# Hand-over of the projected q, k and v from ScalarE to VectorE in the multi-query attention stage: order of the ScalarE copies and the semaphores around them

A Trainium2 kernel in raw Bass, reviewed for correctness before it was run.

## The reference

~~~python
import numpy as np
import jax
import jax.numpy as jnp
def _softmax(x, axis=-1):
    return jax.nn.softmax(x, axis=axis)
def _gelu(x):
    return jax.nn.gelu(x, approximate=True)
def _silu(x):
    return jax.nn.silu(x)
def _sigmoid(x):
    return jax.nn.sigmoid(x)
def _layernorm(x, axis=-1, eps=1e-05):
    m = jnp.mean(x, axis=axis, keepdims=True)
    v = jnp.var(x, axis=axis, keepdims=True)
    return (x - m) / jnp.sqrt(v + eps)
def _scatter_add(tgt, idx, src, axis=0):
    return tgt.at[idx].add(src)
def _segment_sum(src, seg, n):
    return jax.ops.segment_sum(src, seg, n)
kernel_name = 'mk_sandwich_d1_jaxref_r8_35064e'
def setup_inputs(seed: int=0):
    np.random.seed(seed)
    _w = jnp.asarray
    def _L0_attn_setup():
        import jax, jax.numpy as jnp
        import numpy as np
        D_MODEL = 128
        NUM_HEADS = 16
        HEAD_DIM = D_MODEL // NUM_HEADS
        key = jax.random.key(seed)
        ks = jax.random.split(key, 9)
        B, S = (4, 256)
        s = 1.0 / np.sqrt(D_MODEL)
        return {'x': jax.random.normal(ks[0], (B, S, D_MODEL), dtype=jnp.float32), 'Wq': jax.random.normal(ks[1], (D_MODEL, D_MODEL), dtype=jnp.float32) * s, 'bq': jnp.zeros((D_MODEL,), dtype=jnp.float32), 'Wk': jax.random.normal(ks[2], (D_MODEL, HEAD_DIM), dtype=jnp.float32) * s, 'bk': jnp.zeros((HEAD_DIM,), dtype=jnp.float32), 'Wv': jax.random.normal(ks[3], (D_MODEL, HEAD_DIM), dtype=jnp.float32) * s, 'bv': jnp.zeros((HEAD_DIM,), dtype=jnp.float32), 'Wo': jax.random.normal(ks[4], (D_MODEL, D_MODEL), dtype=jnp.float32) * s, 'bo': jnp.zeros((D_MODEL,), dtype=jnp.float32)}
    _L0_attn_in = _L0_attn_setup()
    def _L0_ffn_setup():
        import jax, jax.numpy as jnp
        import numpy as np
        DIM = 128
        DEPTH = 6
        HEADS = 16
        DIM_HEAD = 64
        WINDOW = 32
        INNER = HEADS * DIM_HEAD
        DIM_INNER = int(DIM * 4 * 2 / 3)
        QK_SCALE = 8.0
        def shift_tokens(t):
            a, s = jnp.split(t, 2, -1)
            s = jnp.pad(s, ((0, 0), (1, 0), (0, 0)))[:, :-1]
            return jnp.concatenate([a, s], -1)
        def l2norm(t):
            return t / jnp.maximum(jnp.linalg.norm(t, axis=-1, keepdims=True), 1e-12)
        def rotate_half(x):
            x1, x2 = jnp.split(x, 2, -1)
            return jnp.concatenate([-x2, x1], -1)
        def rotary_tables(n):
            half = jnp.arange(0, DIM_HEAD, 2, dtype=jnp.float32)
            inv_freq = 1.0 / 10000.0 ** (half / DIM_HEAD)
            t = jnp.arange(n, dtype=jnp.float32)
            freqs = t[:, None] * inv_freq[None, :]
            freqs = jnp.concatenate([freqs, freqs], -1)
            base_scale = (half + 0.4 * DIM_HEAD) / (1.4 * DIM_HEAD)
            power = (t - n // 2) / (WINDOW // 2)
            scale = base_scale[None, :] ** power[:, None]
            scale = jnp.concatenate([scale, scale], -1)
            return (freqs, scale)
        def local_attention(q, k, v):
            b, h, n, d = q.shape
            w = WINDOW
            nw = n // w
            bq = q.reshape(b, h, nw, w, d)
            bk = k.reshape(b, h, nw, w, d)
            bv = v.reshape(b, h, nw, w, d)
            def look(t):
                p = jnp.pad(t, ((0, 0), (0, 0), (1, 0), (0, 0), (0, 0)))
                return jnp.concatenate([p[:, :, :nw], p[:, :, 1:]], axis=3)
            bk2, bv2 = (look(bk), look(bv))
            seq = jnp.arange(n).reshape(nw, w)
            seq_p = jnp.pad(seq, ((1, 0), (0, 0)), constant_values=-1)
            jt = jnp.concatenate([seq_p[:nw], seq_p[1:]], axis=1)
            it = seq[:, :, None]
            jb = jt[:, None, :]
            mask = (it < jb) | (it > jb + w) | (jb == -1)
            sim = jnp.einsum('bhwie,bhwje->bhwij', bq, bk2) * QK_SCALE
            sim = jnp.where(mask, -jnp.finfo(sim.dtype).max, sim)
            attn = jax.nn.softmax(sim, -1)
            out = jnp.einsum('bhwij,bhwje->bhwie', attn, bv2)
            return out.reshape(b, h, n, d)
        def attn_layer(x, Wqkv, qs, ksc, Wo):
            b, n, _ = x.shape
            qkv = x @ Wqkv
            q, k, v = jnp.split(qkv, 3, -1)
            sh = lambda t: t.reshape(b, n, HEADS, DIM_HEAD).transpose(0, 2, 1, 3)
            q, k, v = (sh(q), sh(k), sh(v))
            q = l2norm(q) * qs
            k = l2norm(k) * ksc
            freqs, scale = rotary_tables(n)
            cos, sin = (jnp.cos(freqs), jnp.sin(freqs))
            q = q * cos * scale + rotate_half(q) * sin * scale
            inv = 1.0 / scale
            k = k * cos * inv + rotate_half(k) * sin * inv
            out = local_attention(q, k, v)
            out = out.transpose(0, 2, 1, 3).reshape(b, n, INNER)
            return out @ Wo
        def ffn_layer(x, g, bln, W1, b1, W2, b2):
            mu = x.mean(-1, keepdims=True)
            var = ((x - mu) ** 2).mean(-1, keepdims=True)
            xn = (x - mu) / jnp.sqrt(var + 1e-05) * g + bln
            hg = xn @ W1 + b1
            a, gate = jnp.split(hg, 2, -1)
            return a * jax.nn.gelu(gate, approximate=False) @ W2 + b2
        key = jax.random.key(seed)
        ks = jax.random.split(key, 8)
        B, N = (2, 256)
        init = lambda k, shape: jax.random.normal(k, shape, jnp.float32) * 0.02
        return {'x': jax.random.normal(ks[0], (B, N, DIM), jnp.float32), 'Wqkv': init(ks[1], (DEPTH, DIM, 3 * INNER)), 'q_scale': jnp.ones((DEPTH, DIM_HEAD), jnp.float32), 'k_scale': jnp.ones((DEPTH, DIM_HEAD), jnp.float32), 'Wo': init(ks[2], (DEPTH, INNER, DIM)), 'ln_g': jnp.ones((DEPTH, DIM), jnp.float32), 'ln_b': jnp.zeros((DEPTH, DIM), jnp.float32), 'W1': init(ks[3], (DEPTH, DIM, 2 * DIM_INNER)), 'b1': jnp.zeros((DEPTH, 2 * DIM_INNER), jnp.float32), 'W2': init(ks[4], (DEPTH, DIM_INNER, DIM)), 'b2': jnp.zeros((DEPTH, DIM), jnp.float32)}
    _L0_ffn_in = _L0_ffn_setup()
    _d = {'L0_attn_x': _L0_attn_in['x'], 'L0_attn_Wq': _L0_attn_in['Wq'], 'L0_attn_bq': _L0_attn_in['bq'], 'L0_attn_Wk': _L0_attn_in['Wk'], 'L0_attn_bk': _L0_attn_in['bk'], 'L0_attn_Wv': _L0_attn_in['Wv'], 'L0_attn_bv': _L0_attn_in['bv'], 'L0_attn_Wo': _L0_attn_in['Wo'], 'L0_attn_bo': _L0_attn_in['bo'], 'L0_ffn_Wqkv': _L0_ffn_in['Wqkv'], 'L0_ffn_q_scale': _L0_ffn_in['q_scale'], 'L0_ffn_k_scale': _L0_ffn_in['k_scale'], 'L0_ffn_Wo': _L0_ffn_in['Wo'], 'L0_ffn_ln_g': _L0_ffn_in['ln_g'], 'L0_ffn_ln_b': _L0_ffn_in['ln_b'], 'L0_ffn_W1': _L0_ffn_in['W1'], 'L0_ffn_b1': _L0_ffn_in['b1'], 'L0_ffn_W2': _L0_ffn_in['W2'], 'L0_ffn_b2': _L0_ffn_in['b2']}
    _x0 = _d['L0_attn_x']
    _d['L0_attn_x'] = jax.random.normal(jax.random.fold_in(jax.random.key(seed), 1), (8, 512, 128), dtype=_x0.dtype)
    del _x0
    return _d
def reference(L0_attn_x, L0_attn_Wq, L0_attn_bq, L0_attn_Wk, L0_attn_bk, L0_attn_Wv, L0_attn_bv, L0_attn_Wo, L0_attn_bo, L0_ffn_Wqkv, L0_ffn_q_scale, L0_ffn_k_scale, L0_ffn_Wo, L0_ffn_ln_g, L0_ffn_ln_b, L0_ffn_W1, L0_ffn_b1, L0_ffn_W2, L0_ffn_b2):
    def _L0_attn_ref(x, Wq, bq, Wk, bk, Wv, bv, Wo, bo):
        import jax, jax.numpy as jnp
        import numpy as np
        D_MODEL = 128
        NUM_HEADS = 16
        HEAD_DIM = D_MODEL // NUM_HEADS
        B, S, _ = x.shape
        H, Dh = (NUM_HEADS, HEAD_DIM)
        Q = (x @ Wq + bq).reshape(B, S, H, Dh).transpose(0, 2, 1, 3)
        K = x @ Wk + bk
        V = x @ Wv + bv
        A = jnp.einsum('bhqd,bkd->bhqk', Q, K)
        causal = jnp.tril(jnp.ones((S, S), dtype=bool))
        A = jnp.where(causal, A, -jnp.inf)
        P = jax.nn.softmax(A / np.sqrt(Dh).astype(np.float32), axis=-1)
        O = jnp.einsum('bhqk,bkd->bhqd', P, V)
        O = O.transpose(0, 2, 1, 3).reshape(B, S, H * Dh)
        return O @ Wo + bo
    def _L0_ffn_ref(x, Wqkv, q_scale, k_scale, Wo, ln_g, ln_b, W1, b1, W2, b2):
        import jax, jax.numpy as jnp
        import numpy as np
        DIM = 128
        DEPTH = 6
        HEADS = 16
        DIM_HEAD = 64
        WINDOW = 32
        INNER = HEADS * DIM_HEAD
        DIM_INNER = int(DIM * 4 * 2 / 3)
        QK_SCALE = 8.0
        def shift_tokens(t):
            a, s = jnp.split(t, 2, -1)
            s = jnp.pad(s, ((0, 0), (1, 0), (0, 0)))[:, :-1]
            return jnp.concatenate([a, s], -1)
        def l2norm(t):
            return t / jnp.maximum(jnp.linalg.norm(t, axis=-1, keepdims=True), 1e-12)
        def rotate_half(x):
            x1, x2 = jnp.split(x, 2, -1)
            return jnp.concatenate([-x2, x1], -1)
        def rotary_tables(n):
            half = jnp.arange(0, DIM_HEAD, 2, dtype=jnp.float32)
            inv_freq = 1.0 / 10000.0 ** (half / DIM_HEAD)
            t = jnp.arange(n, dtype=jnp.float32)
            freqs = t[:, None] * inv_freq[None, :]
            freqs = jnp.concatenate([freqs, freqs], -1)
            base_scale = (half + 0.4 * DIM_HEAD) / (1.4 * DIM_HEAD)
            power = (t - n // 2) / (WINDOW // 2)
            scale = base_scale[None, :] ** power[:, None]
            scale = jnp.concatenate([scale, scale], -1)
            return (freqs, scale)
        def local_attention(q, k, v):
            b, h, n, d = q.shape
            w = WINDOW
            nw = n // w
            bq = q.reshape(b, h, nw, w, d)
            bk = k.reshape(b, h, nw, w, d)
            bv = v.reshape(b, h, nw, w, d)
            def look(t):
                p = jnp.pad(t, ((0, 0), (0, 0), (1, 0), (0, 0), (0, 0)))
                return jnp.concatenate([p[:, :, :nw], p[:, :, 1:]], axis=3)
            bk2, bv2 = (look(bk), look(bv))
            seq = jnp.arange(n).reshape(nw, w)
            seq_p = jnp.pad(seq, ((1, 0), (0, 0)), constant_values=-1)
            jt = jnp.concatenate([seq_p[:nw], seq_p[1:]], axis=1)
            it = seq[:, :, None]
            jb = jt[:, None, :]
            mask = (it < jb) | (it > jb + w) | (jb == -1)
            sim = jnp.einsum('bhwie,bhwje->bhwij', bq, bk2) * QK_SCALE
            sim = jnp.where(mask, -jnp.finfo(sim.dtype).max, sim)
            attn = jax.nn.softmax(sim, -1)
            out = jnp.einsum('bhwij,bhwje->bhwie', attn, bv2)
            return out.reshape(b, h, n, d)
        def attn_layer(x, Wqkv, qs, ksc, Wo):
            b, n, _ = x.shape
            qkv = x @ Wqkv
            q, k, v = jnp.split(qkv, 3, -1)
            sh = lambda t: t.reshape(b, n, HEADS, DIM_HEAD).transpose(0, 2, 1, 3)
            q, k, v = (sh(q), sh(k), sh(v))
            q = l2norm(q) * qs
            k = l2norm(k) * ksc
            freqs, scale = rotary_tables(n)
            cos, sin = (jnp.cos(freqs), jnp.sin(freqs))
            q = q * cos * scale + rotate_half(q) * sin * scale
            inv = 1.0 / scale
            k = k * cos * inv + rotate_half(k) * sin * inv
            out = local_attention(q, k, v)
            out = out.transpose(0, 2, 1, 3).reshape(b, n, INNER)
            return out @ Wo
        def ffn_layer(x, g, bln, W1, b1, W2, b2):
            mu = x.mean(-1, keepdims=True)
            var = ((x - mu) ** 2).mean(-1, keepdims=True)
            xn = (x - mu) / jnp.sqrt(var + 1e-05) * g + bln
            hg = xn @ W1 + b1
            a, gate = jnp.split(hg, 2, -1)
            return a * jax.nn.gelu(gate, approximate=False) @ W2 + b2
        for i in range(DEPTH):
            x = attn_layer(shift_tokens(x), Wqkv[i], q_scale[i], k_scale[i], Wo[i]) + x
            x = ffn_layer(shift_tokens(x), ln_g[i], ln_b[i], W1[i], b1[i], W2[i], b2[i]) + x
        return x
    x = L0_attn_x
    x = x + _layernorm(_L0_attn_ref(_layernorm(x, axis=-1), L0_attn_Wq, L0_attn_bq, L0_attn_Wk, L0_attn_bk, L0_attn_Wv, L0_attn_bv, L0_attn_Wo, L0_attn_bo), axis=-1)
    x = x + _layernorm(_L0_ffn_ref(_layernorm(x, axis=-1), L0_ffn_Wqkv, L0_ffn_q_scale, L0_ffn_k_scale, L0_ffn_Wo, L0_ffn_ln_g, L0_ffn_ln_b, L0_ffn_W1, L0_ffn_b1, L0_ffn_W2, L0_ffn_b2), axis=-1)
    return x
_drawn_inputs = setup_inputs
def setup_inputs(seed=0):
    import zlib
    import numpy as np
    out = dict(_drawn_inputs(seed))
    spreads = {'L0_attn_bq': (0.0, 0.1),
     'L0_attn_bk': (0.0, 2.0),
     'L0_attn_bv': (0.0, 0.1),
     'L0_attn_bo': (0.0, 0.1),
     'L0_ffn_q_scale': (1.0, 0.6),
     'L0_ffn_k_scale': (1.0, 0.6),
     'L0_ffn_ln_g': (1.0, 0.6),
     'L0_ffn_ln_b': (0.0, 0.8),
     'L0_ffn_b1': (0.0, 0.8),
     'L0_ffn_b2': (0.0, 0.358)}
    factors = {'L0_ffn_W1': 4.48, 'L0_ffn_W2': 4.391}
    for name, (base, spread) in spreads.items():
        noise = np.random.default_rng([zlib.crc32(name.encode()), seed]).standard_normal(out[name].shape)
        drawn = base * np.exp(spread * noise) if base else spread * noise
        out[name] = jnp.asarray(drawn.astype(out[name].dtype))
    for name, factor in factors.items():
        out[name] = (out[name] * factor).astype(out[name].dtype)
    return out
~~~

## The kernel before

This version passed the check below.

Parts that the change does not touch are left out, as marked.

~~~python
from contextlib import ExitStack
import numpy as np
import concourse.bass as bass
from concourse.bass import OrderedEngineSet
from concourse import mybir
from concourse.alu_op_type import AluOpType as ALU
ACT = mybir.ActivationFunctionType
AX = mybir.AxisListType
F32 = mybir.dt.float32
F32R = mybir.dt.float32r
BF16 = mybir.dt.bfloat16
I32 = mybir.dt.int32
P = 128
B, S, D = 8, 512, 128
TILES = S // P
MQA_H, MQA_D = 16, 8
DEPTH, H, DH = 6, 16, 64
INNER = H * DH
WINDOW = 32
FF = int(D * 4 * 2 / 3)
FC = -(-FF // P)
FR = FF - (FC - 1) * P
BIAS_ROW = 96
QK_SCALE = 8.0
MASKED = -1e30
LOWEST = -3e38
LN_EPS = 1e-5
L2_EPS2 = 1e-24
class Events:
    def __init__(self, semaphore, per, ahead=1):
        self.sem, self.per, self.credit = semaphore, per, per * ahead
# ... lines 32 to 45 left out
def constants_stage(nc, c, x_in, credits, arrived):
    with ExitStack() as ctx:
        zeroed = ctx.enter_context(nc.semaphore("zeroed"))
        selected = ctx.enter_context(nc.semaphore("selected"))
        loaded = ctx.enter_context(nc.semaphore("loaded"))
        spread = ctx.enter_context(nc.semaphore("spread"))
# ... lines 52 to 66 left out
        @block.vector
        def _(dve):
            nc.vector.memset(arrived["w1"][:, :, :], 0.0)
            nc.vector.memset(arrived["w2"][:, FC - 1, :], 0.0)
            nc.vector.memset(arrived["ffn_col"][:, :], 0.0)
            nc.vector.memset(c["ones"][:, :], 1.0)
            nc.vector.memset(c["mean_of"][:, :], 1.0 / D)
            nc.vector.memset(c["minus_half"][:, :], -0.5)
            nc.vector.memset(c["guess_bias"][:, :], GUESS_BIAS)
            nc.vector.memset(c["three"][:, :], 3.0 + GUESS_ERROR)
            nc.vector.memset(c["twelve"][:, :], 12.0)
            nc.vector.memset(c["ident"][:, :], 0.0)
            nc.vector.memset(c["ident_bf"][:, :], 0.0)
            nc.vector.memset(c["mask_qk"][:, :], 0.0)
            nc.vector.memset(c["mask_kq"][:, :], 0.0)
            nc.vector.memset(c["mask_win"][0:WINDOW, :], 0.0)
            nc.vector.memset(c["mask_first"][0:WINDOW, :], 0.0).then_inc(zeroed, 1)
        @block.gpsimd
        def _(pool):
            pool.wait_ge(zeroed, 1)
            step = [0]
            def select(out, pattern, compare, base, fill, channel):
                nc.gpsimd.affine_select(out=out, in_=out, compare_op=compare, fill=fill, base=base,
                                        pattern=pattern, channel_multiplier=channel).then_inc(selected, 1)
                step[0] += 1
                pool.wait_ge(selected, step[0])
            select(c["ident"][:, :], [[-1, P]], ALU.not_equal, 0, 1.0, 1)
            select(c["ident_bf"][:, :], [[-1, P]], ALU.not_equal, 0, 1.0, 1)
            select(c["mask_qk"][:, :], [[-1, P]], ALU.is_ge, 0, MASKED, 1)
            select(c["mask_kq"][:, :], [[1, P]], ALU.is_ge, 0, MASKED, -1)
            for mask in ("mask_win", "mask_first"):
                own = c[mask][0:WINDOW, :].rearrange("p (h k) -> p h k", k=2 * WINDOW)
                select(own, [[0, 8], [1, 2 * WINDOW]], ALU.is_ge, 0, MASKED, -1)
                select(own, [[0, 8], [-1, 2 * WINDOW]], ALU.is_ge, WINDOW, MASKED, 1)
            select(c["mask_first"][0:WINDOW, :].rearrange("p (h k) -> p h k", k=2 * WINDOW),
                   [[0, 8], [1, 2 * WINDOW]], ALU.is_ge, -WINDOW, MASKED, 0)
SLOTS = 32
AHEAD = 5
GROUPS = MQA_H * SLOTS // P
PER_GROUP = MQA_H // GROUPS
QKV_W = D + 2 * MQA_D
SCORE_SCALE = float(np.float32(1.0) / np.sqrt(np.float32(MQA_D)))
PROB_AT = {0: 0, 1: 512, 3: 896, 2: 1024}
PROB_BANKS = ((0,), (1, 3), (2,))
PROBS_W = 1280
def mqa_events(sem):
    return {
        **{f"{name}{k}": Events(sem(f"a_{name}{k}"), n) for name, n in (("stats", 2), ("var", 1), ("rstd", 1))
           for k in range(3)},
        "v": Events(sem("a_v"), 1),
        "xn": Events(sem("a_xn"), 1), "xnT_full": Events(sem("a_xnT_full"), 1), "xnT": Events(sem("a_xnT"), 1),
        "qkv_full": Events(sem("a_qkv_full"), 2), "hi": Events(sem("a_hi"), 2), "lo": Events(sem("a_lo"), 2),
        "t1_full": Events(sem("a_t1_full"), 5), "t1": Events(sem("a_t1"), 5), "k_half": Events(sem("a_k_half"), 1),
        "s_full": Events(sem("a_s_full"), MQA_H * TILES), "s_max": Events(sem("a_s_max"), MQA_H * TILES),
        "m_hi": Events(sem("a_m_hi"), GROUPS), "m": Events(sem("a_m"), GROUPS),
        "t2_full": Events(sem("a_t2_full"), GROUPS), "t2": Events(sem("a_t2"), GROUPS),
        "st_full": Events(sem("a_st_full"), 3 * MQA_H), "exp": Events(sem("a_exp"), 3 * MQA_H),
        "pv_full": Events(sem("a_pv_full"), GROUPS), "pv": Events(sem("a_pv"), GROUPS),
        "k1": Events(sem("a_k1"), 1),
        "pvT_full": Events(sem("a_pvT_full"), GROUPS), "recip": Events(sem("a_recip"), GROUPS),
        "attn": Events(sem("a_attn"), GROUPS),
        "oT_full": Events(sem("a_oT_full"), 1), "oT": Events(sem("a_oT"), 1), "proj": Events(sem("a_proj"), 1),
        "o": Events(sem("a_o"), 1), "x2": Events(sem("a_x2"), 1), "y": Events(sem("a_y"), 1),
        "yT_full": Events(sem("a_yT_full"), 1), "yT": Events(sem("a_yT"), 1),
    }
def mqa_stage(nc, c, e, weights, residual, first_layer):
    with ExitStack() as ctx:
        def sb(name, shape, dt=F32):
            return ctx.enter_context(nc.sbuf_tensor(name, shape, dt))
        def bank(name):
            return ctx.enter_context(nc.psum_tensor(name, [P, 512], F32))
        wqkv = sb("a_wqkv", [P, QKV_W])
        bqkv = sb("a_bqkv", [1, QKV_W])
        wo, bo = sb("a_wo", [P, D]), sb("a_bo", [1, D])
        stat6, stat = sb("a_stat6", [P, 3, TILES, 6]), sb("a_stat", [P, 3, TILES, 2])
        var, rstd = sb("a_varb", [P, 3, TILES]), sb("a_rstdb", [P, 3, TILES])
        xn, xnT = sb("a_xnb", [P, TILES, D]), sb("a_xnTb", [P, S])
        qa = sb("a_qa", [P, TILES, MQA_H, SLOTS], F32R)
        ka = sb("a_ka", [P, TILES, PER_GROUP, SLOTS], F32R)
        va = sb("a_va", [P, TILES, SLOTS])
        qT0 = sb("a_qT0", [P, GROUPS, S], F32R)
        qT1 = sb("a_qT1", [P, GROUPS, S], F32R)
        kT = sb("a_kT", [P, PER_GROUP, S], F32R)
        kT1 = sb("a_kT1", [P, PER_GROUP, S], F32R)
        v_next = sb("a_v_next", [P, TILES, MQA_D])
        row_max = sb("a_row_max", [P, TILES, MQA_H])
        probs = sb("a_probs", [P, 2, PER_GROUP, PROBS_W])
        pv = sb("a_pvb", [P, S])
        recip = sb("a_recipb", [P, GROUPS, TILES, PER_GROUP])
        attn, attnT = sb("a_attnb", [P, TILES, D]), sb("a_attnTb", [P, S])
        o, y = sb("a_ob", [P, TILES, D]), sb("a_yb", [P, TILES, D])
        carrier = sb("a_carrier", [P, 1])
        turn = [bank("a_turn0"), bank("a_turn1")]
        score = [bank("a_score0"), bank("a_score1")]
        scoreT = [bank("a_scoreT0"), bank("a_scoreT1"), bank("a_scoreT2")]
        pv_bank = bank("a_pv_bank")
        w_loaded = ctx.enter_context(nc.semaphore("a_w_loaded"))
        padded = ctx.enter_context(nc.semaphore("a_padded"))
        stored = ctx.enter_context(nc.semaphore("a_stored"))
        block = ctx.enter_context(nc.Block())
        ident, ident_bf, ones = c["ident"], c["ident_bf"], c["ones"]
        x_tok, xT = c["x_tok"], c["xT"]
        pvT = turn[1][:, :].rearrange("p (t h s) -> p t h s", t=TILES, h=PER_GROUP)
# ... lines 170 to 177 left out
        def _(sp):
            at = 0
            for w, b_, n in (("Wq", "bq", D), ("Wk", "bk", MQA_D), ("Wv", "bv", MQA_D)):
                sp.dma_start(wqkv[:, at:at + n], weights[w]).then_inc(w_loaded, 16)
                sp.dma_start(bqkv[:, at:at + n], weights[b_].rearrange("(a n) -> a n", a=1)).then_inc(w_loaded, 16)
# ... lines 183 to 194 left out
        def _(pool):
# ... lines 196 to 198 left out
            nc.gpsimd.memset(kT[:, :, :].bitcast(F32), 0.0)
            nc.gpsimd.memset(ka[:, :, :, :].bitcast(F32), 0.0).then_inc(padded, 1)
            pool.wait_ge(padded, 1)
            nc.gpsimd.memset(ka[:, :, :, 24:26].bitcast(F32), 1.0)
            nc.gpsimd.memset(va[:, :, MQA_D:MQA_D + 1], 1.0).then_inc(padded, 1)
            def inverse_deviation(norm, b):
                pool.wait_ge(e[f"var{norm}"].sem, e[f"var{norm}"].at(1, b))
# ... lines 206 to 228 left out
        def _(pe):
# ... lines 230 to 249 left out
                                            start=False, stop=True)
                    at += n
                last.then_inc(e["st_full"].sem, 1)
            def weighted_values(b, g, kt):
                if kt == 0:
                    pe.wait_ge(e["exp"].sem, e["exp"].at(3 * PER_GROUP * (g + 1), b))
                    pe.wait_ge(e["pv"].sem, e["pv"].at(g, b))
                    if g == 0:
                        pe.wait_ge(e["v"].sem, e["v"].at(1, b))
                for i in range(PER_GROUP):
                    last = nc.tensor.matmul(pv_bank[32 * i:32 * i + 32, kt * P:S], va[:, kt, :],
                                            probs[:, g % 2, i, PROB_AT[kt]:PROB_AT[kt] + S - kt * P],
                                            start=(kt == 0), stop=(kt == TILES - 1))
                if kt == TILES - 1:
                    last.then_inc(e["pv_full"].sem, 1)
            def turn_with_max(b, g):
                pe.wait_ge(e["m"].sem, e["m"].at(g + 1, b))
                turned(b, 0, stacked(g), "t2_full", ("t2", g + 1, 0))
            def head(b, shifted=None, for_max=None, weighted=None, between=None):
                for what, k in (("T", 0), ("S", 0), ("T", 1), ("S", 1), ("T", 2), ("S", 2), ("V", 0), ("S", 3)):
                    if what == "T" and shifted:
                        scoresT(b, *shifted, k)
                    elif what == "S" and for_max:
                        scores(*for_max, k)
                    elif what == "V" and weighted:
                        for kt in weighted[1]:
                            weighted_values(b, weighted[0], kt)
                    if (what, k) == ("S", 1) and between:
                        between()
            user = {}
            def free(bank_, b):
                if bank_ in user:
                    name, k, ahead = user[bank_]
                    pe.wait_ge(e[name].sem, e[name].at(k, b + ahead))
            def next_sequence():
                for bank_, (name, k, ahead) in user.items():
                    user[bank_] = (name, k, ahead - 1)
            def turned(b, bank_, sources, full, used):
                free(bank_, b)
                for t, source in enumerate(sources):
                    last = nc.tensor.transpose(turn[bank_][:, t * P:(t + 1) * P], source, ident[:, :])
                last.then_inc(e[full].sem, 1)
                user[bank_] = used
            def turn_values(b, g):
                pe.wait_ge(e["pv"].sem, e["pv"].at(g + 1, b))
                turned(b, 1, [pv[:, t * P:(t + 1) * P] for t in range(TILES)], "pvT_full", ("attn", g + 1, 0))
            def turn_xn(b):
                pe.wait_ge(e["xn"].sem, e["xn"].at(1, b + 1))
                turned(b, 0, [xn[:, t, :] for t in range(TILES)], "xnT_full", ("xnT", 1, 1))
            def project(b, u):
                pe.wait_ge(e["xnT"].sem, e["xnT"].at(1, b + 1))
                free(0, b)
                for t in (2 * u, 2 * u + 1):
                    out = turn[0][:, (t % 2) * QKV_W:(t % 2 + 1) * QKV_W]
                    nc.tensor.matmul(out, xnT[:, t * P:(t + 1) * P], wqkv[:, :], start=True, stop=False)
                    last = nc.tensor.matmul(out, ones[0:1, 0:P], bqkv[0:1, :], start=False, stop=True)
                last.then_inc(e["qkv_full"].sem, 1)
                user[0] = ("lo", u + 1, 1)
            def stacked(g):
                return [qa[:, t, g * PER_GROUP:(g + 1) * PER_GROUP, :].bitcast(F32).rearrange("p r s -> p (r s)")
                        for t in range(TILES)]
            def turn_keys(b):
                pe.wait_ge(e["lo"].sem, e["lo"].at(2, b + 1))
                turned(b, 0, [ka[:, t, :, :].bitcast(F32).rearrange("p r s -> p (r s)") for t in range(TILES)],
                       "t1_full", ("t1", 1, 1))
            def turn_queries(b, g):
                if g == 0:
                    pe.wait_ge(e["k_half"].sem, e["k_half"].at(1, b + 1))
                turned(b, 0, stacked(g), "t1_full", ("t1", g + 2, 1))
            def turn_attn(b):
                pe.wait_ge(e["attn"].sem, e["attn"].at(GROUPS, b))
                turned(b, 0, [attn[:, t, :] for t in range(TILES)], "oT_full", ("oT", 1, 0))
            def project_out(b):
                pe.wait_ge(e["oT"].sem, e["oT"].at(1, b))
                free(1, b)
                for t in range(TILES):
                    out = turn[1][:, t * P:(t + 1) * P]
                    nc.tensor.matmul(out, attnT[:, t * P:(t + 1) * P], wo[:, :], start=True, stop=False)
                    last = nc.tensor.matmul(out, ones[0:1, 0:P], bo[0:1, :], start=False, stop=True)
                last.then_inc(e["proj"].sem, 1)
                user[1] = ("o", 1, 0)
            def turn_y(b, ahead):
                pe.wait_ge(e["y"].sem, e["y"].at(1, b + ahead))
                turned(b, 0, [y[:, t, :] for t in range(TILES)], "yT_full", ("yT", 1, ahead))
            def sequence(b, first=False, last=False):
                pe.wait_ge(e["k1"].sem, e["k1"].at(1, b))
                pe.wait_ge(e["t1"].sem, e["t1"].at(5, b))
                for g in range(GROUPS):
                    pe.wait_ge(e["t2"].sem, e["t2"].at(g + 1, b))
                    for i in range(PER_GROUP):
                        h = g * PER_GROUP + i
                        then = h + AHEAD
                        head(b, shifted=(g, i), weighted=(g - 1, (i,)) if g else None,
                             for_max=(b, then // PER_GROUP, then % PER_GROUP) if then < MQA_H else None,
                             between=(lambda: turn_with_max(b, g + 1)) if i == 3 and g + 1 < GROUPS else None)
                        if g >= 2 and i == 0:
                            turn_values(b, g - 2)
                        if (g, i) == (1, 1) and not first:
                            turn_y(b, -1)
                        if last:
                            continue
                        if (g, i) == (2, 2):
                            turn_xn(b)
                        elif g == 3 and i < 2:
                            project(b, i)
                        elif (g, i) == (3, 2):
                            turn_keys(b)
                        elif (g, i) == (3, 3):
                            turn_queries(b, 0)
                if last:
                    turn_values(b, GROUPS - 2)
                    head(b, weighted=(GROUPS - 1, range(TILES)))
                    turn_values(b, GROUPS - 1)
                    turn_attn(b)
                    project_out(b)
                    turn_y(b, 0)
                    return
                pe.wait_ge(e["t1"].sem, e["t1"].at(2, b + 1))
                head(b, for_max=(b + 1, 0, 0), weighted=(GROUPS - 1, (0, 1)))
                turn_values(b, GROUPS - 2)
                head(b, for_max=(b + 1, 0, 1), weighted=(GROUPS - 1, (2, 3)), between=lambda: turn_queries(b, 1))
                head(b, for_max=(b + 1, 0, 2), between=lambda: turn_queries(b, 2))
                turn_values(b, GROUPS - 1)
                head(b, for_max=(b + 1, 0, 3))
                turn_attn(b)
                turn_queries(b, 3)
                project_out(b)
                head(b, for_max=(b + 1, 1, 0), between=lambda: turn_first(b))
            def turn_first(b):
                pe.wait_ge(e["m"].sem, e["m"].at(1, b + 1))
                turned(b, 0, stacked(0), "t2_full", ("t2", 1, 1))
            turn_xn(-1)
            for u in range(2):
                project(-1, u)
            turn_keys(-1)
            for g in range(GROUPS):
                turn_queries(-1, g)
            pe.wait_ge(e["t1"].sem, e["t1"].at(3, 0))
            for i in range(PER_GROUP):
                head(-1, for_max=(0, 0, i))
            head(-1, for_max=(0, 1, 0), between=lambda: turn_first(-1))
            next_sequence()
            each(pe, sequence, next_sequence)
        @block.scalar
        def _(act):
            act.wait_ge(padded, 2)
            def copy(out, in_):
                return nc.scalar.activation(out, in_, ACT.Copy)
            def exps(b, g, i):
                h = g * PER_GROUP + i
                for n_bank, (at, n) in enumerate(((0, 512), (512, 512), (1024, 256))):
                    act.wait_ge(e["st_full"].sem, e["st_full"].at(3 * h + n_bank + 1, b))
                    if n_bank == 0 and i == 0:
                        act.wait_ge(e["pv_full"].sem, e["pv_full"].at(g - 1, b))
                    nc.scalar.activation(probs[:, g % 2, i, at:at + n], scoreT[n_bank][:, 0:n], ACT.Exp,
                                         scale=SCORE_SCALE).then_inc(e["exp"].sem, 1)
            def turned_input(b):
                act.wait_ge(e["xnT_full"].sem, e["xnT_full"].at(1, b + 1))
                copy(xnT[:, :], turn[0][:, :]).then_inc(e["xnT"].sem, 1)
            def hi_parts(b, u):
                act.wait_ge(e["qkv_full"].sem, e["qkv_full"].at(u + 1, b + 1))
                qkv = turn[0][:, 0:2 * QKV_W].rearrange("p (t n) -> p t n", t=2)
                two = slice(2 * u, 2 * u + 2)
                q = qkv[:, :, 0:D].rearrange("p t (h d) -> p t h d", d=MQA_D)
                k = qkv[:, :, D:D + MQA_D].unsqueeze(2).broadcast_to([P, 2, PER_GROUP, MQA_D])
                copy(qa[:, two, :, 0:8], q)
                copy(qa[:, two, :, 16:24], q)
                copy(ka[:, two, :, 0:8], k)
                copy(ka[:, two, :, 8:16], k)
                copy(v_next[:, two, :], qkv[:, :, D + MQA_D:QKV_W]).then_inc(e["hi"].sem, 1)
            def keys_turned(b):
                act.wait_ge(e["t1_full"].sem, e["t1_full"].at(1, b + 1))
                for i in range(PER_GROUP // 2):
                    rows = slice(32 * i, 32 * i + 32)
                    last = copy(kT[rows, i, :], turn[0][rows, :])
                last.then_inc(e["t1"].sem, 1)
            def queries_turned(b, g):
                act.wait_ge(e["t1_full"].sem, e["t1_full"].at(g + 2, b + 1))
                copy(qT0[:, g, :], turn[0][:, :]).then_inc(e["t1"].sem, 1)
            def values_next(b):
                copy(va[:, :, 0:MQA_D], v_next[:, :, :]).then_inc(e["v"].sem, 1)
            def values_group(b, g):
                act.wait_ge(e["pv_full"].sem, e["pv_full"].at(g + 1, b))
                copy(pv[:, :], pv_bank[:, :]).then_inc(e["pv"].sem, 1)
            def attn_turned(b):
                act.wait_ge(e["oT_full"].sem, e["oT_full"].at(1, b))
                copy(attnT[:, :], turn[0][:, :]).then_inc(e["oT"].sem, 1)
            def output_turned(b):
                act.wait_ge(e["yT_full"].sem, e["yT_full"].at(1, b))
                out = xT[:, bass.ds(b, 1), 1:S + 1].rearrange("p a n -> p (a n)")
                copy(out, turn[0][:, :]).then_inc(e["yT"].sem, 1)
            def turned_with_max(b, g):
                act.wait_ge(e["t2_full"].sem, e["t2_full"].at(g + 1, b))
                copy(qT1[:, g, :], turn[0][:, :]).then_inc(e["t2"].sem, 1)
            def sequence(b, first=False, last=False):
                for g in range(GROUPS):
                    for i in range(PER_GROUP):
                        exps(b, g, i)
                        if i == 3 and g + 1 < GROUPS:
                            turned_with_max(b, g + 1)
                        if g >= 1 and i == 3:
                            values_group(b, g - 1)
                        if (g, i) == (1, 1) and not first:
                            output_turned(b - 1)
                        if last:
                            continue
                        if (g, i) == (2, 2):
                            turned_input(b)
                        elif g == 3 and i < 2:
                            hi_parts(b, i)
                        elif (g, i) == (3, 2):
                            keys_turned(b)
                        elif (g, i) == (3, 3):
                            queries_turned(b, 0)
                if last:
                    values_group(b, GROUPS - 1)
                    attn_turned(b)
                    output_turned(b)
                    return
                queries_turned(b, 1)
                values_group(b, GROUPS - 1)
# ... lines 471 to 485 left out
        def _(dve):
# ... lines 487 to 509 left out
            def weighted(b, g):
                dve.wait_ge(e["pvT_full"].sem, e["pvT_full"].at(g + 1, b))
                nc.vector.reciprocal(recip[:, g, :, :], pvT[:, :, :, MQA_D]).then_inc(e["recip"].sem, 1)
                dve.wait_ge(e["recip"].sem, e["recip"].at(g + 1, b))
                width = PER_GROUP * MQA_D
                nc.vector.tensor_tensor(
                    attn[:, :, g * width:(g + 1) * width].rearrange("p t (h d) -> p t h d", d=MQA_D),
                    pvT[:, :, :, 0:MQA_D], recip[:, g, :, :].unsqueeze(3).broadcast_to([P, TILES, PER_GROUP, MQA_D]),
                    ALU.mult).then_inc(e["attn"].sem, 1)
            def lo_parts(b, u):
                dve.wait_ge(e["hi"].sem, e["hi"].at(u + 1, b + 1))
                qkv = turn[0][:, 0:2 * QKV_W].rearrange("p (t n) -> p t n", t=2)
                two = slice(2 * u, 2 * u + 2)
                q = qkv[:, :, 0:D].rearrange("p t (h d) -> p t h d", d=MQA_D)
                k = qkv[:, :, D:D + MQA_D].unsqueeze(2).broadcast_to([P, 2, PER_GROUP, MQA_D])
                nc.vector.tensor_tensor(qa[:, two, :, 8:16], q, qa[:, two, :, 0:8].bitcast(F32), ALU.subtract)
                nc.vector.memset(qa[:, two, :, 24:26].bitcast(F32), 0.0)
                nc.vector.tensor_tensor(ka[:, two, :, 16:24], k, ka[:, two, :, 0:8].bitcast(F32),
                                        ALU.subtract).then_inc(e["lo"].sem, 1)
            def other_keys(b):
                dve.wait_ge(e["t1_full"].sem, e["t1_full"].at(1, b + 1))
# ... lines 531 to 616 left out
QKV = 3 * INNER
PAIRS = H // 2
HALF = PAIRS // 2
KEYS = 2 * WINDOW
WINDOWS = P // WINDOW
LOADS = 9 + 2 * FC + 2
PART = {"q": 0, "k": 1, "v": 2}
HALVES = S // (2 * P)
PER = TILES // HALVES
HS = PER * P
STEPS = B * HALVES
LEAD = 2
G_COL, B_COL = 2 * FC, 2 * FC + 1
GUESS_SCALE = float(-0.5 * np.log(2.0) / 2 ** 23)
GUESS_BIAS = float(0.5 * np.log(2.0) * (127 - 0.043))
GUESS_ERROR = 3.33e-4
ROOT_SCALE = 16.0
LAST_COPIED = (("q_T", "k_T"), ("q_T", "k_T"))
LAG = 2
CYCLE = {
# ... lines 637 to 645 left out
NEXT_WEIGHTS = {
# ... lines 647 to 652 left out
FFN = ("XF", "mean", "XC", "FSQ", "var", "FV", "FP", "spread", "XM", "XH", "XL", "GG", "GEL", "AA", "AM", "F4", "XN")
RELEASE = {"Tq": ("q_T", 1), "Tk": ("k_T", 1), "X": ("pT", 1), "V": ("attn", 1), "O": ("oT", 1), "W": ("x_mid", 1),
           "mean": ("centred", 1), "var": ("xn", 1), "GG": ("gelu", FC), "AA": ("gated", FC),
           "F4": ("x_new", 1)}
RINGS = ("Tq", "Tk", "X", "V", "O", "W", "mean", "var", "GG", "AA", "F4")
# ... lines 658 to 669 left out
SLOT = slots()
# ... lines 671 to 699 left out
def layer_events(sem):
    each = lambda *names: {n: Events(sem(n), PER, LEAD + 1) for n in names}
    twice = lambda *names: {n: Events(sem(n), 2 * PER, LEAD + 1) for n in names}
    once = lambda *names: {n: Events(sem(n), 1, LEAD + 1) for n in names}
    return {
        **each("xs_in", "xs_hi", "xs", "floor", "guess", "norm"), "newton": Events(sem("newton"), 7 * PER, LEAD + 1),
        **each(*(f"{w}_{n}" for w in "qk" for n in ("proj", "square", "rotated", "sums", "added", "ready", "T_full", "T"))),
        **each("v_proj", "v"), **{f"v_moved{m}": Events(sem(f"v_moved{m}"), 160, LEAD + 1) for m in range(PER)},
        **each("masked", "s_full", "row_max", "shifted", "exp", "denom", "recip", "pT_full", "pT", "pv_full", "attn"),
        **each("oT_full", "oT"),
        **once("w_full", "x_mid", "xf", "mean_full", "centred", "f_square", "var_full", "f_var", "f_rstd", "spread_full", "xn", "xn_hi",
               "xn_lo", "xb", "gate_full", "up_full", "y_full", "x_new"),
        "gelu": Events(sem("gelu"), FC, LEAD + 1), "gated": Events(sem("gated"), FC, LEAD + 1),
    }
def load_layer(sp, arrived, w, layer):
# ... lines 715 to 718 left out
    for k in range(2):
        half = slice(k * QKV // 2, (k + 1) * QKV // 2)
        load(arrived["qkv"][:, half], w["Wqkv"][one, :, half].rearrange("a k n -> (a k) n"))
    for k in range(2):
        load(arrived["w1"][:, k, 0:FF], w["W1"][one, :, k * FF:(k + 1) * FF].rearrange("a k n -> (a k) n"))
# ... lines 724 to 734 left out
def arriving(sb, sem):
    return {"qkv": sb("in_qkv", [P, QKV]), "w1": sb("in_w1", [P, 2, FC * P]), "w2": sb("in_w2", [P, FC, D]),
            "ffn_col": sb("in_ffn_col", [P, 2 * FC + 2]),
            "qs": sb("in_qs", [P, DH]), "ks": sb("in_ks", [P, DH]), "tables": sb("tables_sb", [P, 4, TILES, DH]),
            "loaded": sem("w_arrived"), "tables_loaded": sem("tables_loaded")}
def layers_stage(nc, c, e, w, arrived):
    with ExitStack() as ctx:
        def sb(name, shape, dt=F32):
            return ctx.enter_context(nc.sbuf_tensor(name, shape, dt))
        def banks(name):
            return ctx.enter_context(nc.psum_tensor(name, [P, 2 * 512], F32))
        def sem(name):
            return ctx.enter_context(nc.semaphore(name))
        in_qkv, in_w1, in_w2, in_col = arrived["qkv"], arrived["w1"], arrived["w2"], arrived["ffn_col"]
        in_qs, in_ks = arrived["qs"], arrived["ks"]
        tables, loaded, tables_loaded = arrived["tables"], arrived["loaded"], arrived["tables_loaded"]
# ... lines 751 to 779 left out
        wo_loaded, p_w2 = sem("wo_loaded"), sem("p_w2")
        p_hi, p_lo = ({x: sem(f"p_{part}_{x}") for x in ("q0", "q1", "k0", "k1", "v0", "v1")} for part in ("hi", "lo"))
        p_w1_hi, p_col, p_used = sem("p_w1_hi"), sem("p_col"), sem("p_used")
        p_w1_lo = sem("p_w1_lo")
# ... lines 784 to 1115 left out
        def _(act):
            act.wait_ge(padded, 2)
            def copy(out, in_):
                return nc.scalar.activation(out, in_, ACT.Copy)
            def step(s_, t, token, when, b, new):
                kind = s_[0]
                w_, p = kind[-1], when[1]
                if kind == "XSa":
                    wait_tile(act, "v_proj", t - 2, when)
                    slot = slice((t % PER) * P, (t % PER + 1) * P)
                    wait_tile(act, "xs", t - 2, when)
                    copy(xs[low, slot], columns(b, p, t, low, 0, P))
                    copy(xs[high, slot], columns(b, p, t, high, -1, P - 1)).then_inc(e["xs_in"].sem, 1)
                    wait_tile(act, "xs_in", t, when)
                    copy(xs_hi[:, slot], xs[:, slot]).then_inc(e["xs_hi"].sem, 1)
                elif kind in ("Qq", "Qk"):
                    if w_ == "q":
# ... lines 1133 to 1137 left out
                elif kind == "EV":
                    wait_moved(act, t + 1 - TILES, when)
                    wait_tile(act, "v_proj", t, when)
                    copy(v[:, where(b, p, t)[1], :, :, 0:DH].rearrange("p a i d -> p i a d"),
                         proj[:, :].rearrange("p (i a d) -> p i a d", a=2, d=DH)).then_inc(e["v"].sem, 1)
                elif kind == "IG":
# ... lines 1144 to 1148 left out
                elif kind == "EQ":
                    wait_tile(act, "s_full", t - 2, when)
                    wait_tile(act, "q_T_full", t, when)
                    copy(qT[:, t % 2, :, :], ring[SLOT[f"Tq:{in_cycle('Tq', t)}"]][:, :].rearrange("p (i n) -> p i n", n=P))\
                        .then_inc(e["q_T"].sem, 1)
                elif kind == "EK":
                    wait_tile(act, "s_full", t - 1, when)
                    wait_tile(act, "k_T_full", t, when)
                    copy(kT[:, :, (t % PER) * P:(t % PER + 1) * P],
                         ring[SLOT[f"Tk:{in_cycle('Tk', t)}"]][:, :].rearrange("p (i n) -> p i n", n=P))\
                        .then_inc(e["k_T"].sem, 1)
                elif kind == "MK":
                    mask = c["mask_first" if where(b, p, t)[1] == 0 else "mask_win"]
                    wait_tile(act, "shifted", t - 1, when)
                    copy(score[:, :].rearrange("p (a k) -> p a k", a=2),
                         mask[:, :].unsqueeze(1).broadcast_to([P, 2, 512])).then_inc(e["masked"].sem, 1)
                elif kind == "EXP":
                    wait_tile(act, "shifted", t, when)
                    nc.scalar.activation(probs[:, :, :, :], probs[:, :, :, :], ACT.Exp).then_inc(e["exp"].sem, 1)
                elif kind == "EX":
                    wait_tile(act, "pv_full", t - 1, when)
                    wait_tile(act, "pT_full", t, when)
                    copy(pT[:, :, :], ring[SLOT[f"X:{in_cycle('X', t)}"]][:, :].rearrange("p (i n) -> p i n", n=P))\
                        .then_inc(e["pT"].sem, 1)
                elif kind == "EO":
                    if t % PER == 0:
                        wait_pair(act, "w_full", t - 1, when)
                    wait_tile(act, "oT_full", t, when)
                    copy(attnT[:, :, (t % PER) * P:(t % PER + 1) * P], ring[SLOT[f"O:{in_cycle('O', t)}"]][:, :].rearrange("p (i n) -> p i n", n=P))\
                        .then_inc(e["oT"].sem, 1)
                elif kind == "NO":
                    act.wait_ge(wo_loaded, new * 16 + 16)
                elif kind[:3] == "hi_":
# ... lines 1182 to 1186 left out
                    cols = columns_of(x)
                    copy(qkv_hi[:, cols], in_qkv[:, cols]).then_inc(p_hi[x], 1)
                elif kind == "NF":
                    act.wait_ge(loaded, all_loaded(new))
                    wait_half(act, "up_full", when, 0)
                    copy(w1_hi[:, :, :], in_w1[:, :, :]).then_inc(p_w1_hi, 1)
                elif kind == "XF":
                    wait_half(act, "centred", when, 0)
                    wait_half(act, "x_mid", when)
                    copy(xf[low, 0:HS], columns(b, p, -PER * LAG, low, 0, HS))
                    if where(b, p, -PER * LAG)[1] == 0:
                        copy(xf[high, 0:HS + 1], columns(b, p, -PER * LAG, high, -1, HS)).then_inc(e["xf"].sem, 1)
                    else:
                        copy(xf[high, 0:1], xf[high, HS:HS + 1])
                        copy(xf[high, 1:HS], columns(b, p, -PER * LAG, high, 0, HS - 1)).then_inc(e["xf"].sem, 1)
                elif kind == "FSQ":
                    wait_half(act, "centred", when)
# ... lines 1204 to 1343 left out
def output_stage(nc, c, residual, out_dram):
    with ExitStack() as ctx:
        def sb(name, shape, dt=F32):
            return ctx.enter_context(nc.sbuf_tensor(name, shape, dt))
        def sem(name):
            return ctx.enter_context(nc.semaphore(name))
# ... lines 1350 to 1352 left out
        turn = [ctx.enter_context(nc.psum_tensor(f"o_turn{b}", [P, S], F32)) for b in range(B)]
# ... lines 1354 to 1406 left out
def program(nc, a, out_dram):
    with ExitStack() as ctx:
        def sb(name, shape, dt=F32):
            return ctx.enter_context(nc.sbuf_tensor(name, shape, dt))
        def sem(name):
            return ctx.enter_context(nc.semaphore(name))
# ... lines 1413 to 1428 left out
        residual = nc.dram_tensor("residual", (P, B * TILES, D), F32, kind="Internal").ap()
        with nc.sbuf_tensor("x_tok", [P, B * TILES, D], F32) as x_tok:
# ... lines 1431 to 1436 left out
FFN_INPUTS = ("Wqkv", "q_scale", "k_scale", "Wo", "ln_g", "ln_b", "W1", "b1", "W2", "b2")
def kernel(**inputs):
# ... lines 1439 to 1443 left out
    args = {n: nc.dram_tensor(n, a.shape, mybir.dt.from_np(a.dtype), kind="ExternalInput").ap()
            for n, a in arrays.items()}
    out = nc.dram_tensor("out", (B, S, D), F32, kind="ExternalOutput").ap()
# ... lines 1447 to 1449 left out
~~~

## The change

The fp32 projections are split into a rounded high part, copied by ScalarE, and a remainder, subtracted by VectorE. VectorE needs only the first copies of q and k, so those are issued first and `hi` is raised right after them. The second copies of q and k and the copy of v follow and raise a new event, `again`. TensorE waits for `again` before it projects the next two tiles into the bank and before it turns the keys, so the remainders can be computed while ScalarE finishes its copies.

~~~diff
--- before.py
+++ after.py
@@ -114,9 +114,9 @@
         **{f"{name}{k}": Events(sem(f"a_{name}{k}"), n) for name, n in (("stats", 2), ("var", 1), ("rstd", 1))
            for k in range(3)},
         "v": Events(sem("a_v"), 1),
         "xn": Events(sem("a_xn"), 1), "xnT_full": Events(sem("a_xnT_full"), 1), "xnT": Events(sem("a_xnT"), 1),
-        "qkv_full": Events(sem("a_qkv_full"), 2), "hi": Events(sem("a_hi"), 2), "lo": Events(sem("a_lo"), 2),
+        "qkv_full": Events(sem("a_qkv_full"), 2), "hi": Events(sem("a_hi"), 2), "again": Events(sem("a_again"), 2), "lo": Events(sem("a_lo"), 2),
         "t1_full": Events(sem("a_t1_full"), 5), "t1": Events(sem("a_t1"), 5), "k_half": Events(sem("a_k_half"), 1),
         "s_full": Events(sem("a_s_full"), MQA_H * TILES), "s_max": Events(sem("a_s_max"), MQA_H * TILES),
         "m_hi": Events(sem("a_m_hi"), GROUPS), "m": Events(sem("a_m"), GROUPS),
         "t2_full": Events(sem("a_t2_full"), GROUPS), "t2": Events(sem("a_t2"), GROUPS),
@@ -297,8 +297,10 @@
                 pe.wait_ge(e["xn"].sem, e["xn"].at(1, b + 1))
                 turned(b, 0, [xn[:, t, :] for t in range(TILES)], "xnT_full", ("xnT", 1, 1))
             def project(b, u):
                 pe.wait_ge(e["xnT"].sem, e["xnT"].at(1, b + 1))
+                if u:
+                    pe.wait_ge(e["again"].sem, e["again"].at(1, b + 1))
                 free(0, b)
                 for t in (2 * u, 2 * u + 1):
                     out = turn[0][:, (t % 2) * QKV_W:(t % 2 + 1) * QKV_W]
                     nc.tensor.matmul(out, xnT[:, t * P:(t + 1) * P], wqkv[:, :], start=True, stop=False)
@@ -308,8 +310,9 @@
             def stacked(g):
                 return [qa[:, t, g * PER_GROUP:(g + 1) * PER_GROUP, :].bitcast(F32).rearrange("p r s -> p (r s)")
                         for t in range(TILES)]
             def turn_keys(b):
+                pe.wait_ge(e["again"].sem, e["again"].at(2, b + 1))
                 pe.wait_ge(e["lo"].sem, e["lo"].at(2, b + 1))
                 turned(b, 0, [ka[:, t, :, :].bitcast(F32).rearrange("p r s -> p (r s)") for t in range(TILES)],
                        "t1_full", ("t1", 1, 1))
             def turn_queries(b, g):
@@ -412,12 +415,12 @@
                 two = slice(2 * u, 2 * u + 2)
                 q = qkv[:, :, 0:D].rearrange("p t (h d) -> p t h d", d=MQA_D)
                 k = qkv[:, :, D:D + MQA_D].unsqueeze(2).broadcast_to([P, 2, PER_GROUP, MQA_D])
                 copy(qa[:, two, :, 0:8], q)
+                copy(ka[:, two, :, 0:8], k).then_inc(e["hi"].sem, 1)
                 copy(qa[:, two, :, 16:24], q)
-                copy(ka[:, two, :, 0:8], k)
                 copy(ka[:, two, :, 8:16], k)
-                copy(v_next[:, two, :], qkv[:, :, D + MQA_D:QKV_W]).then_inc(e["hi"].sem, 1)
+                copy(v_next[:, two, :], qkv[:, :, D + MQA_D:QKV_W]).then_inc(e["again"].sem, 1)
             def keys_turned(b):
                 act.wait_ge(e["t1_full"].sem, e["t1_full"].at(1, b + 1))
                 for i in range(PER_GROUP // 2):
                     rows = slice(32 * i, 32 * i + 32)
~~~

## The check

The check is the build for the chip, then a run in the instruction-level simulator with its race detector on. The run must end, and the outputs must be finite and agree with the reference within bounds. The ways it can end:

A. it passes
B. a data race: two accesses to the same memory (SBUF, PSUM or DRAM) that nothing orders, a PSUM bank conflict among them
C. a semaphore race: a wait that different increments can meet, or an increment or clear that is not ordered with a wait and can change what the wait sees
D. deadlock or hang: instructions wait on each other for ever, whether the build finds the cycle, the simulator stops, or the run times out
E. NaN or inf turns up in an output or on the way
F. wrong values: finite, but they differ from the reference by more than the check allows
G. a read of memory that was never written or still holds another tile's data, or an access out of bounds
H. the build refuses the kernel: no space, an operand or instruction that the hardware rules do not allow, or a check of the builder such as low-precision accumulation
I. the chip stops the program with an error

## The review, before the run

**Data needed by `lo_parts`.** VectorE reads `qa[..., 0:8]` and `ka[..., 0:8]`. ScalarE writes both before the increment on `copy(ka[:, two, :, 0:8], k).then_inc(e["hi"].sem, 1)`. The old code already relied on one increment covering earlier ScalarE copies. Safe.

**SBUF writes that now overlap in time.** ScalarE writes `qa` slots 16:24, `ka` slots 8:16 and `v_next`. VectorE writes `qa` slots 8:16 and 24:26 and `ka` slots 16:24. The element sets are disjoint.

**`turn[0]` written again.** `project(b, 1)` waits for `again` at 1 and, through `free`, for `lo` at 1. `turn_keys` waits for `again` at 2 and `lo` at 2. Both readers are therefore finished before TensorE overwrites the bank. Safe.

**`qa`, `ka` read by TensorE.** `turn_keys` waits for both second events. `turn_queries` follows it in TensorE order. Safe.

**`v_next` to `va`.** `values_next` has no wait of its own. In `sequence` it can only follow `queries_turned`, whose `t1_full` comes after `turn_keys`, and that waits for `again` at 2. Safe.

**Counts.** `again` is declared with 2 per sequence, and `hi_parts` runs for u = 0 and 1, so each sequence gives 2 increments. Waits use `at(1, b + 1)` and `at(2, b + 1)`, the same indexing as `hi` and `lo`. Its credit is 2, like theirs. The code that hands out credits is not shown; it presumably walks the event dictionary.

**Deadlock.** ScalarE raises `again` without waiting for VectorE. TensorE waits for it only after issuing the matching `qkv_full`. No cycle. The two event tables hold about 100 semaphores, so one more should fit.

**Numerics, shapes.** The same copies run with the same operands; only their order changes.

**PSUM bank `turn[0]`, the least trusted place.** `bank(name)` makes `[P, 512]` F32, which is 2 KiB per partition: exactly one bank. `hi_parts` and `lo_parts` both view `turn[0][:, 0:2 * QKV_W]`, columns 0:288, on all 128 partitions and so all four quadrants.

Before the change, `hi` came with the fifth and last ScalarE copy, so VectorE entered the bank only after ScalarE had left it. Now `hi` comes with the second copy. Three ScalarE reads of the bank remain: q into `qa` 16:24 (256 elements per partition), k into `ka` 8:16 (64), and v into `v_next` (16).

After `dve.wait_ge(e["hi"].sem, ...)`, VectorE at once issues `tensor_tensor(qa[:, two, :, 8:16], q, ...)`, whose first input is 256 elements of the same bank. Its later subtract reads k there too. No wait orders these against the three ScalarE reads: `again` is waited for by TensorE only.

The overlap is not marginal. At ScalarE's fixed cost of roughly 190 ns plus 0.83 ns per element, the q copy alone takes about 400 ns. The first VectorE subtract takes a similar time and starts as soon as `hi` is seen. It happens for both u, in every sequence but the last and in the prologue.

The Trainium skill's PSUM page says that ScalarE and VectorE may not be in one bank and 32-partition quadrant together, read against read included. It reports a collision error and mostly wrong data for the readers.

Elsewhere this stage respects that. `keys_turned` takes only `rows = slice(32 * i, 32 * i + 32)` for two quadrants, and `other_keys`, which waits for the same `t1_full`, presumably takes the other two. Here both engines use every quadrant. A detector that checks bank conflicts should report this pair. The remaining doubt is whether it counts two reads.

The repair is to give VectorE a wait for `again` before it reads the bank, which loses the overlap, or to have ScalarE make the second copies from SBUF.

Chances: A 0.20, B 0.72, C 0.02, D 0.02, E 0.005, F 0.01, G 0.005, H 0.01, I 0.01.

Forecast: B

## The result

The version failed with a data race.

~~~text
PsumBankConflict: PSUM bank conflict (core 0): DVE READ(a_turn0) and the earlier Activation READ(a_turn0) both use PSUM bank 0, partitions 0-31, and nothing orders them: the earlier instruction is Activation instruction #6 and engine DVE is only synchronized with Activation instructions through #3. Two engines may not access one 2048-byte PSUM bank within the same 32-partition quadrant at the same time, reads included and whether or not their bytes overlap (here partitions 0-127 on Activation and 0-127 on DVE): the bank is one single-ported RAM per partition and the hardware does not arbitrate. On trn2 the NEFF runs to completion and NRT reports TRAINIUM_NC_ERROR_TYPE_PSUM_COLLISION (NRT_EXEC_COMPLETED_WITH_ERR, code 1004), a colliding read can return corrupted data and a colliding Activation or DVE write is mostly dropped; measured for every pairing of a PE write, an Activation read or write and a DVE read or write in one block, clean across quadrants and across banks. Order the two with a semaphore wait, or put them on different banks. (neuron-cc's scheduler fences such pairs, in a pass concourse does not run; Tile serializes the accesses to each PSUM bank.)
Prior Instruction I-2344 : ACT Activation out=[dt.float32@a_v_next_set:[[32, 128], [1, 16]]] in=[dt.float32@a_turn0_set+136:[[512, 128], [144, 2], [1, 8]], 0, 1, 0] func=ActivationFunctionType.Copy  update:S[a_again]++1
Current Instruction I-2954 : DVE TensorTensor wait:S[a_hi]>=3 out=[dt.float32r@a_qa_set+8:[[2048, 128], [32, 32], [1, 8]]] in=[dt.float32@a_turn0_set:[[512, 128], [144, 2], [1, 128]], dt.float32@a_qa_set:[[2048, 128], [32, 32], [1, 8]]] op=AluOpType.subtract 
~~~

## The repair

A later version passed the same check. Against the failing version:

~~~diff
--- before.py
+++ after.py
@@ -292,20 +292,18 @@
                 user[bank_] = used
             def turn_values(b, g):
                 pe.wait_ge(e["pv"].sem, e["pv"].at(g + 1, b))
                 turned(b, 1, [pv[:, t * P:(t + 1) * P] for t in range(TILES)], "pvT_full", ("attn", g + 1, 0))
             def turn_xn(b):
                 pe.wait_ge(e["xn"].sem, e["xn"].at(1, b + 1))
                 turned(b, 0, [xn[:, t, :] for t in range(TILES)], "xnT_full", ("xnT", 1, 1))
             def project(b, u):
                 pe.wait_ge(e["xnT"].sem, e["xnT"].at(1, b + 1))
-                if u:
-                    pe.wait_ge(e["again"].sem, e["again"].at(1, b + 1))
                 free(0, b)
                 for t in (2 * u, 2 * u + 1):
                     out = turn[0][:, (t % 2) * QKV_W:(t % 2 + 1) * QKV_W]
                     nc.tensor.matmul(out, xnT[:, t * P:(t + 1) * P], wqkv[:, :], start=True, stop=False)
                     last = nc.tensor.matmul(out, ones[0:1, 0:P], bqkv[0:1, :], start=False, stop=True)
                 last.then_inc(e["qkv_full"].sem, 1)
                 user[0] = ("lo", u + 1, 1)
             def stacked(g):
                 return [qa[:, t, g * PER_GROUP:(g + 1) * PER_GROUP, :].bitcast(F32).rearrange("p r s -> p (r s)")
@@ -410,22 +408,23 @@
                 act.wait_ge(e["xnT_full"].sem, e["xnT_full"].at(1, b + 1))
                 copy(xnT[:, :], turn[0][:, :]).then_inc(e["xnT"].sem, 1)
             def hi_parts(b, u):
                 act.wait_ge(e["qkv_full"].sem, e["qkv_full"].at(u + 1, b + 1))
                 qkv = turn[0][:, 0:2 * QKV_W].rearrange("p (t n) -> p t n", t=2)
                 two = slice(2 * u, 2 * u + 2)
                 q = qkv[:, :, 0:D].rearrange("p t (h d) -> p t h d", d=MQA_D)
                 k = qkv[:, :, D:D + MQA_D].unsqueeze(2).broadcast_to([P, 2, PER_GROUP, MQA_D])
                 copy(qa[:, two, :, 0:8], q)
-                copy(ka[:, two, :, 0:8], k).then_inc(e["hi"].sem, 1)
-                copy(qa[:, two, :, 16:24], q)
-                copy(ka[:, two, :, 8:16], k)
-                copy(v_next[:, two, :], qkv[:, :, D + MQA_D:QKV_W]).then_inc(e["again"].sem, 1)
+                copy(ka[:, two, :, 0:8], k)
+                copy(v_next[:, two, :], qkv[:, :, D + MQA_D:QKV_W]).then_inc(e["hi"].sem, 1)
+                act.wait_ge(e["hi"].sem, e["hi"].at(u + 1, b + 1))
+                copy(qa[:, two, :, 16:24], qa[:, two, :, 0:8].bitcast(F32))
+                copy(ka[:, two, :, 8:16], ka[:, two, :, 0:8].bitcast(F32)).then_inc(e["again"].sem, 1)
             def keys_turned(b):
                 act.wait_ge(e["t1_full"].sem, e["t1_full"].at(1, b + 1))
                 for i in range(PER_GROUP // 2):
                     rows = slice(32 * i, 32 * i + 32)
                     last = copy(kT[rows, i, :], turn[0][rows, :])
                 last.then_inc(e["t1"].sem, 1)
             def queries_turned(b, g):
                 act.wait_ge(e["t1_full"].sem, e["t1_full"].at(g + 2, b + 1))
                 copy(qT0[:, g, :], turn[0][:, :]).then_inc(e["t1"].sem, 1)
~~~

## Which parts matter

Each of these was run through the same check:

- only the part of the repair at lines 301 to 302 (from `if u:`) of the failing version: failed with a data race, as before
- only the part of the repair at lines 419 to 422 (from `copy(ka[:, two, :, 0:8], k).then_inc(e["hi"].sem, 1)`) of the failing version: passed the check

## Why

**The fault.** `turn[0]` is a `[P, 512]` F32 tensor, 2048 bytes per partition, so it is exactly one PSUM bank. ScalarE in `hi_parts` and VectorE in `lo_parts` both read columns of `turn[0][:, 0:2 * QKV_W]` on all 128 partitions, and therefore in every quadrant.

Before the change, `hi` was raised by the last of five ScalarE copies. VectorE waits with `dve.wait_ge(e["hi"].sem, e["hi"].at(u + 1, b + 1))`, so that increment did two jobs. It said that the high parts were in SBUF, and that ScalarE had left the bank.

The change raised `hi` on the second copy, `copy(ka[:, two, :, 0:8], k).then_inc(e["hi"].sem, 1)`. Only the first job survived. Three ScalarE reads of the bank come after it: `copy(qa[:, two, :, 16:24], q)`, `copy(ka[:, two, :, 8:16], k)` and the copy into `v_next`. The new event `again` covers them, but in the code shown only TensorE waits for it, in `project` and `turn_keys`.

**The message.** VectorE's first subtract carries `wait:S[a_hi]>=3` and reads `a_turn0_set` from offset 0. The earlier ScalarE instruction reads `a_turn0_set+136` and updates `S[a_again]`, so it is the `v_next` copy (136 is 128 + 8, the first v column). Both SBUF operands start in tile 0, which makes this u = 0.

The tool says VectorE is ordered with ScalarE through #3, and that the conflicting read is #6. Counting the copy that carries `hi` as #3, the next three copies are #4, #5 and #6, and #6 is the `v_next` copy. The message names one pair; by the code, the q and k copies at #4 and #5 are just as unordered.

**The repair.** The part at lines 419 to 422, run alone, passed. It moves the `v_next` copy ahead and puts `hi` on it, the third and now last ScalarE read of the bank for that u. The two second copies read `qa[:, two, :, 0:8]` and `ka[:, two, :, 0:8]` from SBUF instead of the bank. When VectorE sees `hi`, ScalarE has no read of that bank left for this u. This cures the conflict, since the overlapping accesses are gone. Part of the intended overlap remains: two ScalarE copies still run beside VectorE's work.

The added `act.wait_ge(e["hi"].sem, ...)` orders ScalarE's SBUF reads after its own earlier writes. It does not bear on the bank conflict. Whether the check would pass without it was not run.

The part at lines 301 to 302, which removes TensorE's `again` wait from `project`, failed as before when run alone. It has nothing to do with this fault, because that wait does not order ScalarE's reads of the bank after `hi` against VectorE's reads for the same u. With the other part in place the wait is no longer needed to protect the bank: `free(0, b)` waits for `lo`, `lo` follows `hi`, and `hi` now covers every ScalarE read of the bank in `hi_parts` for that u. The full repair, without that wait, passed.

The `again` wait in `turn_keys` stays. It still orders ScalarE's late writes into `qa` and `ka` before the transposes that read them.

**Not settled.** A version that keeps the failing order and adds a VectorE wait for `again` before `lo_parts` was not run. Neither was one that moves only the q and k sources to SBUF.

## On a chip

It would very likely do harm on a chip: the Trainium skill's PSUM page reports that a ScalarE read and a VectorE read meeting in one bank and quadrant raised the collision error on every execute of its test, with colliding readers mostly getting wrong data. The tool message names the same error with status 1004 and says that a colliding read can return corrupted data. No chip run of this kernel is shown, but the copies involved are long enough that the reads would plausibly overlap in time.

## The review in hindsight

The forecast was right. The deciding step was to ask what the old position of `hi` had ordered besides the SBUF data: "VectorE entered the bank only after ScalarE had left it". Listing the three bank reads left after the moved increment, and noting that "`again` is waited for by TensorE only", then gave the unordered pairs, the one the tool names among them.

The suggested repair has a real gap. "or to have ScalarE make the second copies from SBUF" deals with the second q and k copies, but the `v_next` copy has no SBUF source and would still read the bank after `hi`. That copy is the one in the tool's message. The repair that passed also moves it up and raises `hi` on it. The review had listed this read itself a few lines earlier.

The doubt about "whether it counts two reads" is answered by the message: reads are included.

## What to carry to other kernels

When an increment is moved to an earlier instruction, list everything the old position ordered, not only the data the waiter needs. An increment on an engine's last PSUM read also tells the waiting engine that this engine has left the bank. Two engines reading one PSUM bank in the same 32-partition quadrant need an order even when both only read, so check that the event the other engine waits for comes no earlier than the last PSUM read. Where later copies are made from SBUF instead, check that they wait for the writes they read, even when the same engine made them. A new semaphore gives no order to an engine that neither waits for it nor is ordered behind one that does.
